# A change to a kernel

A Trainium2 kernel in raw Bass. Each change is traced through the code before it is run; then its result is given, and at the end why.

## The inputs

From the reference program:

~~~python
kernel_name = 'mk_decoder_postln_d2_seqx_r4_4818c7'
~~~

The reference program's inputs, by name, type and shape:

~~~text
x: float32 [32, 128, 256]
ctx_1024: float32 [32, 128, 256]
L0_attn_Wg: float32 [256, 256]
L0_attn_bg: float32 [256]
L0_attn_Wv: float32 [256, 256]
L0_attn_bv: float32 [256]
L0_attn_Wo: float32 [256, 256]
L0_attn_bo: float32 [256]
L0_xattn_Wq: float32 [256, 256]
L0_xattn_bq: float32 [256]
L0_xattn_Wk: float32 [256, 256]
L0_xattn_bk: float32 [256]
L0_xattn_Wv: float32 [256, 256]
L0_xattn_bv: float32 [256]
L0_xattn_Wo: float32 [256, 256]
L0_xattn_bo: float32 [256]
L0_ffn_w_int8: int32 [256, 256]
L0_ffn_weight_scale: float32 []
L0_ffn_bias: float32 [256]
L1_attn_ln_w: float32 [256]
L1_attn_ln_b: float32 [256]
L1_attn_v_w: float32 [512, 256]
L1_attn_v_b: float32 [512]
L1_attn_mx_w: float32 [1152, 256]
L1_attn_mx_b: float32 [1152]
L1_attn_h_w: float32 [256, 512]
L1_attn_h_b: float32 [256]
L1_attn_qk_gamma: float32 [2, 128]
L1_attn_qk_beta: float32 [2, 128]
L1_attn_ema_delta: float32 [256, 16, 1]
L1_attn_ema_alpha: float32 [256, 16, 1]
L1_attn_ema_beta: float32 [256, 16, 1]
L1_attn_ema_gamma: float32 [256, 16]
L1_attn_ema_omega: float32 [256]
L1_attn_rb_alpha: float32 [1, 128]
L1_attn_rb_beta: float32 [1, 128]
L1_xattn_Wq: float32 [1024, 256]
L1_xattn_bq: float32 [1024]
L1_xattn_Wk: float32 [1024, 256]
L1_xattn_bk: float32 [1024]
L1_xattn_Wv: float32 [1024, 256]
L1_xattn_bv: float32 [1024]
L1_xattn_Wo: float32 [256, 1024]
L1_xattn_bo: float32 [256]
L1_ffn_router_w: float32 [8, 256]
L1_ffn_w1: float32 [8, 256, 1024]
L1_ffn_w2: float32 [8, 1024, 256]
~~~

## The kernel

This version passes the check below. Parts that the changes do not touch are left out, as marked.

~~~python
import math
from contextlib import ExitStack
import numpy as np
import concourse.bass as bass
from concourse import mybir
F32 = mybir.dt.float32
BF16 = mybir.dt.bfloat16
I32 = mybir.dt.int32
U32 = mybir.dt.uint32
ALU = mybir.AluOpType
ACT = mybir.ActivationFunctionType
AX = mybir.AxisListType
P = 128
B, S, D = 32, 128, 256
# ... lines 15 to 176 left out
def l0_attn_heads(nc, x_in, gv, va, rn, lno, ln, ident, wo, bo, x_out):
    G = 4
    GUARD = -1e5
    with ExitStack() as stack:
# ... lines 181 to 183 left out
        after = kit.sb("after", [P, P])
# ... lines 185 to 192 left out
        cm = kit.sb("cm", [P, 2, 2, HALF, P])
        wt = kit.sb("wt", [P, 2, HALF, P])
        e = kit.sb("e", [P, 2, 2, HALF, P])
        on3 = kit.sb("on3", [P, 3, HD])
        rd = kit.sb("rd", [P, 2, 2, P])
        et = kit.sb("et", [P, 2, HALF, P])
        st = kit.sb("st", [P, 2, 5, 2, HALF])
        ot = kit.sb("ot", [P, 2, 2, P])
        x, xb = kit.sb("x", [P, 2, D]), kit.sb("xb", [P, 2, D])
        r = kit.sb("r", [P, 2, G, D])
        y = kit.sb("y", [P, G, D])
        stats = kit.sb("stats", [P, 2, 6])
        mv = kit.sb("mv", [P, 2, G, 2])
        lnm = kit.sb("lnm", [P, 2, 4, G])
        neg, half, eps = (kit.sb(n, [P, G]) for n in ("neg", "half", "eps"))
        ps_s = kit.ps("ps_s", [P, 4, 2, 2, P])
        ps_e = [kit.ps(f"ps_e{i}", [P, 4, P]) for i in range(2)]
        ps_a = [kit.ps(f"ps_a{u}", [P, 4, P]) for u in range(2)]
        names = ("w_loaded", "zeroed", "one_set", "set", "after_cut", "guard_set", "identb_set", "parted", "l_padded", "r_padded", "transposed", "ops_copied",
                 "scored", "tanh_done", "corr_done", "corr_masked", "rows_summed", "denom_done", "inv_done", "inv_summed",
                 "suminv_done", "fit_done", "weighted", "exped", "e_transposed", "et_copied",
                 "applied", "inverted", "divided", "multiplied", "x_biased", "residual_done", "stats_done", "mv_done", "ln_step", "ln_done", "normed")
        (w_loaded, zeroed, one_set, set_, after_cut, guard_set, identb_set, parted, l_padded, r_padded, transposed, ops_copied,
         scored, tanh_done, corr_done, corr_masked, rows_summed, denom_done, inv_done, inv_summed,
         suminv_done, fit_done, weighted, exped, e_transposed, et_copied,
         applied, inverted, divided, multiplied, x_biased, residual_done, stats_done, mv_done, ln_step, ln_done, normed) = (kit.sem(n) for n in names)
        x_loaded = [kit.sem(f"x_loaded{b}") for b in range(2)]
        stored = [kit.sem(f"stored{t}") for t in range(G)]
        def walk(steps):
            for s in range(-2, TILES + 8):
                for lag, g in steps:
                    if 0 <= s - lag < TILES:
                        g(s - lag)
        def flat(a):
            return a.rearrange("p u h -> p (u h)")
        def last_of_group(g):
            return lambda n: g(n // G) if n % G == G - 1 else None
        with nc.Block() as block:
            @block.gpsimd
            def _(pool):
                pool.memset(lpad[:, :, :, :], 0.0).then_inc(zeroed, 1)
                pool.memset(rpad[:, :, :, :], 0.0).then_inc(zeroed, 1)
                pool.memset(ones[:, :], 1.0).then_inc(set_, 1)
                pool.memset(on3[:, 0:3:2, :], 1.0).then_inc(parted, 1)
                pool.memset(on3[:, 1, :], 0.0).then_inc(parted, 1)
                pool.memset(after[:, :], 0.0).then_inc(zeroed, 1)
                pool.memset(half[:, :], -0.5).then_inc(set_, 1)
                pool.memset(neg[:, :], -1.0).then_inc(set_, 1)
                pool.memset(eps[:, :], LN_EPS).then_inc(set_, 1)
                pool.wait_ge(zeroed, 3)
                pool.affine_select(out=after[:, :], in_=after[:, :], compare_op=ALU.is_ge, fill=-1e30, base=0,
                                   pattern=[[-1, P]], channel_multiplier=1).then_inc(after_cut, 1)
                pool.memset(lpad[:, :, :, HD + 1:HD + 2], 1.0).then_inc(one_set, 1)
                pool.memset(rpad[:, :, :, HD:HD + 1], 1.0).then_inc(one_set, 1)
                pool.wait_ge(after_cut, 1)
                pool.wait_ge(one_set, 2)
                pool.wait_ge(set_, 4)
                def pads(n):
                    slot_free(pool, transposed, n, 2, 2)
                    pool.tensor_tensor(lpad[:, n % 2, :, 0:HD], gv[:, n, :].rearrange("p (h d) -> p h d", d=HD), spread(rn[:, n, :], HD), ALU.mult)
                    pool.tensor_copy(lpad[:, n % 2, :, HD:HD + 1], lno[:, n, :].unsqueeze(2)).then_inc(l_padded, 1)
                    pool.tensor_copy(rpad[:, n % 2, :, HD + 1:HD + 2], ln[:, n, :].unsqueeze(2)).then_inc(r_padded, 1)
                def mask_corr(n, u):
                    item_done(pool, corr_done, 2 * n + u)
                    slot_free(pool, weighted, 2 * n + u, 4)
                    pool.tensor_tensor(cm[:, n % 2, u, :, :], c[:, u, :, :], after[:, :].unsqueeze(1).to_broadcast([P, HALF, P]),
                                       ALU.add).then_inc(corr_masked, 1)
                def bias_x(n):
                    if n == 0:
                        pool.wait_ge(w_loaded, 32)
                    item_done(pool, x_loaded[n % 2], n // 2, 16)
                    slot_free(pool, residual_done, n, 2)
                    pool.tensor_tensor(xb[:, n % 2, :], x[:, n % 2, :], b_o[:, :], ALU.add).then_inc(x_biased, 1)
                def roots(g):
                    item_done(pool, mv_done, g, G)
                    slot_free(pool, normed, g, 2, G)
                    pool.tensor_tensor(lnm[:, g % 2, 2, :], mv[:, g % 2, :, 1], eps[:, :], ALU.add).then_inc(ln_step, 1)
                    pool.wait_ge(ln_step, 3 * g + 1)
                    pool.tensor_tensor(lnm[:, g % 2, 0, :], lnm[:, g % 2, 2, :], half[:, :], ALU.pow).then_inc(ln_step, 1)
                    pool.wait_ge(ln_step, 3 * g + 2)
# ... lines 273 to 280 stand in the diff
                sp.dma_start(b_o[:, :], bcast(bo)).then_inc(w_loaded, 16)
                def load(n):
                    slot_free(sp, x_biased, n, 2)
                    sp.dma_start(x[:, n % 2, :], x_in[n, :, :]).then_inc(x_loaded[n % 2], 16)
                def store(n):
                    item_done(sp, normed, n)
                    sp.dma_start(x_out[n, :, :], y[:, n % G, :]).then_inc(stored[n % G], 16)
                unrolled(TILES, [(0, load), (8, store)])
                for t in range(G):
                    sp.wait_ge(stored[t], 16 * TILES // G)
            @block.vector
            def _(dve):
                def small(i):
                    return ps_a[0][:, i, 0:H]
                def correlate(n, u):
                    i = 2 * n + u
                    item_done(dve, tanh_done, i)
                    slot_free(dve, corr_masked, i, 2)
                    slot_free(dve, rows_summed, n, 1)
                    dve.scalar_tensor_tensor(out=c[:, u, :, :].rearrange("p (r g) k -> p r g k", g=2),
                                             in0=f[:, u, :, :].rearrange("p (r g) k -> p r g k", g=2),
                                             scalar=1.0, in1=ps_s[:, :, :, 0, :], op0=ALU.add, op1=ALU.mult).then_inc(corr_done, 1)
                def weigh(n, u):
                    i = 2 * n + u
                    item_done(dve, fit_done, n)
                    item_done(dve, corr_masked, i)
                    slot_free(dve, exped, i, 2)
                    dve.tensor_tensor(wt[:, u, :, :], cm[:, n % 2, u, :, :], spread(small(3)[:, HALF * u:HALF * u + HALF], P), ALU.mult).then_inc(weighted, 1)
                def row_sums(n):
                    item_done(dve, corr_done, 2 * n + 1)
                    dve.tensor_reduce(st[:, n % 2, 0, :, :], c[:, :, :, :], AX.X, ALU.add).then_inc(rows_summed, 1)
                    item_done(dve, rows_summed, n)
                    if n + 1 < TILES:
                        dve.wait_ge(ops_copied, 2 * (n + 1) + 1)
                    dve.tensor_scalar(small(1), flat(st[:, n % 2, 0, :, :]), 0.25 / S, 1.0, ALU.mult, ALU.add).then_inc(denom_done, 1)
                    item_done(dve, denom_done, n)
                    slot_free(dve, inv_summed, n, 2)
                    dve.reciprocal(flat(st[:, n % 2, 1, :, :]), small(1)).then_inc(inv_done, 1)
                def fitness(n):
                    item_done(dve, inv_summed, n)
                    dve.reciprocal(small(2), small(0)).then_inc(suminv_done, 1)
                    item_done(dve, suminv_done, n)
                    dve.scalar_tensor_tensor(out=small(3), in0=flat(st[:, n % 2, 1, :, :]), scalar=0.25, in1=small(2),
                                             op0=ALU.mult, op1=ALU.mult).then_inc(fit_done, 1)
                def divide(n):
                    item_done(dve, applied, n)
                    slot_free(dve, divided, n, 2)
                    dve.reciprocal(rd[:, n % 2, :, :], ps_e[0][:, 2:4, :]).then_inc(inverted, 1)
                    item_done(dve, inverted, n)
                    slot_free(dve, multiplied, n, 2)
                    dve.tensor_tensor(ot[:, n % 2, :, :], ps_e[0][:, 0:2, :], rd[:, n % 2, :, :], ALU.mult).then_inc(divided, 1)
                def residual(n):
                    g, t = n // G, n % G
                    item_done(dve, multiplied, n)
                    item_done(dve, x_biased, n)
                    slot_free(dve, normed, n, 2 * G)
                    dve.tensor_tensor(r[:, g % 2, t, :], ps_e[1][:, 0:2, :].rearrange("p a b -> p (a b)"), xb[:, n % 2, :],
                                      ALU.add).then_inc(residual_done, 1)
                    item_done(dve, residual_done, n)
                    slot_free(dve, mv_done, n, 2)
                    dve.bn_stats(stats[:, n % 2, :], r[:, g % 2, t, :]).then_inc(stats_done, 1)
# ... lines 342 to 348 stand in the diff
                pe.wait_ge(identb_set, 1)
                pe.wait_ge(guard_set, 1)
                pe.wait_ge(set_, 4)
                def transposes(n):
                    item_done(pe, l_padded, n)
                    item_done(pe, r_padded, n)
                    for u in range(2):
                        slot_free(pe, ops_copied, 2 * n + u, 2)
                        if u == 0:
                            slot_free(pe, weighted, n, 2, 2)
                        for g in range(2):
                            at = slice(HALF * u + 4 * g, HALF * u + 4 * g + 4)
                            pe.transpose(ps_a[u][:, g, :], lpad[:, n % 2, at, :].rearrange("p r d -> p (r d)"), ident[:, :])
                            last = pe.transpose(ps_a[u][:, 2 + g, :], rpad[:, n % 2, at, :].rearrange("p r d -> p (r d)"), ident[:, :])
                        last.then_inc(transposed, 1)
                def score(n, u):
                    i = 2 * n + u
                    item_done(pe, ops_copied, i)
                    slot_free(pe, corr_done, i, 1)
                    for g in range(2):
                        for q in range(4):
                            pe.matmul(ps_s[:, q, g, 0, :], ops[32 * q:32 * q + HD, n % 2, u, g, :],
                                      ops[32 * q:32 * q + HD, n % 2, u, g, :], start=True, stop=True)
                    for q in range(4):
                        pe.matmul(ps_s[:, q, :, 1, :], identb[:, :], guardb[:, :, :], start=True, stop=False)
                    for g in range(2):
                        for q in range(4):
                            last = pe.matmul(ps_s[:, q, g, 1, :], ops[32 * q:32 * q + 32, n % 2, u, g, :],
                                             ops[32 * q:32 * q + 32, n % 2, u, 2 + g, :], start=False, stop=g == 1)
                    last.then_inc(scored, 1)
                def sum_inverse(n):
                    item_done(pe, inv_done, n)
                    if n + 1 < TILES:
                        pe.wait_ge(ops_copied, 2 * (n + 1) + 1)
                    pe.matmul(ps_a[0][:, 0, 0:H], ones[:, :], flat(st[:, n % 2, 1, :, :]), start=True, stop=True).then_inc(inv_summed, 1)
                def transpose_e(n, j):
                    i = 4 * n + j
                    item_done(pe, exped, 2 * n + j // 2)
                    if j == 0:
                        slot_free(pe, divided, n, 1)
                    elif j == 1:
                        slot_free(pe, residual_done, n, 1)
                    else:
                        pe.wait_ge(et_copied, i - 1)
                    for h in range(4):
                        last = pe.transpose(ps_e[j % 2][:, h, :], e[:, n % 2, j // 2, 4 * (j % 2) + h, :], ident[:, :])
                    last.then_inc(e_transposed, 1)
                def apply(n):
                    if n == 0:
                        pe.wait_ge(parted, 2)
                    item_done(pe, et_copied, n, 4)
                    for u in range(2):
                        for odd in range(2):
                            for j in range(4):
                                g, q = j // 2, 2 * (j % 2) + odd
                                pe.matmul(ps_e[0][32 * j:32 * j + 32, u, :],
                                                 va[:, n, 4 * u + j, odd:odd + 2, :].rearrange("p a d -> p (a d)"),
                                                 et[:, u, 2 * q + g, :], start=odd == 0, stop=odd == 1)
                        for odd in range(2):
                            for j in range(4):
                                g, q = j // 2, 2 * (j % 2) + odd
                                last = pe.matmul(ps_e[0][32 * j:32 * j + 32, 2 + u, :], on3[:, odd:odd + 2, :].rearrange("p a d -> p (a d)"),
                                                 et[:, u, 2 * q + g, :], start=odd == 0, stop=odd == 1)
                    last.then_inc(applied, 1)
                def multiply(n):
                    if n == 0:
                        pe.wait_ge(w_loaded, 32)
                    item_done(pe, divided, n)
                    item_done(pe, et_copied, n, 4)
                    for k in range(2):
# ... lines 419 to 427 stand in the diff
                act.wait_ge(after_cut, 1)
                act.activation(guardb[:, :, :], after[:, :].unsqueeze(1).to_broadcast([P, 2, P]), ACT.Copy, scale=GUARD / -1e30).then_inc(guard_set, 1)
                def copy_ops(n):
                    for u in range(2):
                        i = 2 * n + u
                        item_done(act, transposed, i)
                        slot_free(act, scored, i, 4)
                        act.activation(ops[:, n % 2, u, :, :], ps_a[u][:, :, :], ACT.Copy).then_inc(ops_copied, 1)
                def guard(n, u):
                    i = 2 * n + u
                    item_done(act, scored, i)
                    slot_free(act, corr_done, i, 2)
                    act.activation(f[:, u, :, :].rearrange("p (r g) k -> p r g k", g=2), ps_s[:, :, :, 1, :], ACT.Tanh, scale=0.5).then_inc(tanh_done, 1)
                def exponentials(n, u):
                    i = 2 * n + u
                    item_done(act, weighted, i)
                    slot_free(act, e_transposed, i, 4, 2)
                    act.activation(e[:, n % 2, u, :, :], wt[:, u, :, :], ACT.Exp).then_inc(exped, 1)
                def copy_et(n):
                    slot_free(act, applied, n, 1)
                    for j in range(4):
                        item_done(act, e_transposed, 4 * n + j)
                        act.activation(et[:, j // 2, 4 * (j % 2):4 * (j % 2) + 4, :], ps_e[j % 2][:, :, :], ACT.Copy).then_inc(et_copied, 1)
                def normalise(n):
                    g, t = n // G, n % G
                    item_done(act, ln_done, g)
# ... lines 454 to 460 stand in the diff
        self.stats = kit.sb("ln_stats", [P, 2, 6])
        self.mv = kit.sb("ln_mv", [P, 2, 2])
        self.ve = kit.sb("ln_ve", [P, 2, 1])
        self.rstd = kit.sb("ln_rstd", [P, 2, 1])
        self.half = kit.sb("ln_half", [P, 1])
        self.spare = kit.sb("ln_spare", [P, 1])
        self.eps = kit.sb("ln_eps", [P, 1])
        self.half_set = kit.sem("ln_half_set")
        self.stats_done, self.mv_done = kit.sem("ln_stats_done"), kit.sem("ln_mv_done")
        self.ve_done, self.rstd_done = kit.sem("ln_ve_done"), kit.sem("ln_rstd_done")
    def preset(self, pool):
        pool.memset(self.half[:, :], -0.5).then_inc(self.half_set, 1)
        pool.memset(self.eps[:, :], LN_EPS).then_inc(self.half_set, 1)
        pool.wait_ge(self.half_set, 2)
    def statistics(self, dve, r, n, u, normed):
        dve.bn_stats(self.stats[:, u, :], r).then_inc(self.stats_done, 1)
        item_done(dve, self.stats_done, n)
        slot_free(dve, normed, n, 2)
        if type(n) is not int:
            dve.memset(self.spare[:, :], 0.0)
        dve.bn_aggr(self.mv[:, u, :], self.stats[:, u, :]).then_inc(self.mv_done, 1)
    def root(self, pool, n, u, normed):
        item_done(pool, self.mv_done, n)
        pool.tensor_tensor(self.ve[:, u, :], self.mv[:, u, 1:2], self.eps[:, :], ALU.add).then_inc(self.ve_done, 1)
        item_done(pool, self.ve_done, n)
        slot_free(pool, normed, n, 2)
        pool.tensor_tensor(self.rstd[:, u, :], self.ve[:, u, :], self.half[:, :], ALU.pow).then_inc(self.rstd_done, 1)
    def apply(self, dve, out, r, n, u, normed):
        item_done(dve, self.rstd_done, n)
        dve.tensor_scalar(out, r, self.mv[:, u, 0:1], self.rstd[:, u, :], ALU.subtract, ALU.mult).then_inc(normed, 1)
def attention_output(nc, name, att, w, bo, x_in, x_out):
    feats = att.shape[2]
    chunks = feats // P
    with ExitStack() as stack:
        kit = Kit(nc, stack, name)
        ident = kit.sb("ident", [P, P])
        wo = kit.sb("wo", [P, chunks, D])
        bias = kit.sb("bias", [P, D])
        a = kit.sb("a", [P, 2, feats])
        at = kit.sb("at", [P, 2, feats])
        x = kit.sb("x", [P, 2, D])
        xb = kit.sb("xb", [P, 2, D])
        r = kit.sb("r", [P, 2, D])
        y = kit.sb("y", [P, 2, D])
        ps_t = [kit.ps(f"ps_t{u}", [P, feats]) for u in range(2)]
        ps_y = [kit.ps(f"ps_y{u}", [P, D]) for u in range(2)]
        w_loaded, b_loaded, made = kit.sem("w_loaded"), kit.sem("b_loaded"), kit.sem("ident_made")
        a_loaded = [kit.sem(f"a_loaded{u}") for u in range(2)]
        x_loaded = [kit.sem(f"x_loaded{u}") for u in range(2)]
        stored = [kit.sem(f"stored{u}") for u in range(2)]
        transposed, at_copied, projected = kit.sem("transposed"), kit.sem("at_copied"), kit.sem("projected")
        x_biased, residual_done, normed = kit.sem("x_biased"), kit.sem("residual_done"), kit.sem("normed")
        norm = NormSteps(kit)
        with nc.Block() as block:
            @block.sync
            def _(sp):
                sp.dma_start(wo[:, :, :], w.rearrange("(k p) n -> p k n", p=P)).then_inc(w_loaded, 16)
                sp.dma_start(bias[:, :], bcast(bo)).then_inc(b_loaded, 16)
                def load(k, u):
                    n = 2 * k + u
                    slot_free(sp, transposed, n, 2)
                    sp.dma_start(a[:, u, :], att[n, :, :]).then_inc(a_loaded[u], 16)
                    slot_free(sp, x_biased, n, 2)
                    sp.dma_start(x[:, u, :], x_in[n, :, :]).then_inc(x_loaded[u], 16)
                pipeline(sp, TILES // 2, 2, [(0, load)])
            @block.tensor
            def _(pe):
                pe.wait_ge(made, 2)
                def transposes(k, u):
                    n = 2 * k + u
                    item_done(pe, a_loaded[u], k, 16)
                    slot_free(pe, at_copied, n, 2)
                    for c in range(chunks):
                        last = pe.transpose(ps_t[u][:, c * P:(c + 1) * P], a[:, u, c * P:(c + 1) * P], ident[:, :])
                    last.then_inc(transposed, 1)
                def project(k, u):
                    n = 2 * k + u
                    if type(n) is int and n == 0:
                        pe.wait_ge(w_loaded, 16)
                    item_done(pe, at_copied, n)
# ... lines 541 to 561 left out
            def _(pool):
# ... lines 563 to 565 left out
                def bias_x(k, u):
# ... lines 567 to 572 left out
                pipeline(pool, TILES // 2, 2, [(1, root), (0, bias_x)])
            @block.vector
            def _(dve):
                def residual(k, u):
# ... lines 577 to 583 left out
                def apply(k, u):
                    n = 2 * k + u
                    slot_free(dve, stored[u], k, 1, 16)
                    norm.apply(dve, y[:, u, :], r[:, u, :], n, u, normed)
                pipeline(dve, TILES // 2, 2, [(0, residual), (1, apply)])
        kit.clear_semaphores()
def l0_xattn(nc, x_in, ctx, wq, wk, wv, wo, bq, bk, bv, bo, parity, x_out):
    G = 4
    NG, GP, PAIRS = TILES // G, G * P, H // 2
    with ExitStack() as stack:
# ... lines 594 to 639 left out
        def walk(steps):
            for s in range(-G, TILES + 8):
                for lag, count, f in steps:
                    if 0 <= s - lag < count:
                        f(s - lag)
        def at_part(i, f):
            return (i - G, TILES, lambda n: f(n // G) if n % G == 0 else None)
        with nc.Block() as block:
            @block.gpsimd
            def _(pool):
# ... lines 650 to 662 left out
                def bias_x(g):
# ... lines 664 to 674 left out
                def roots(g):
# ... lines 676 to 684 left out
                walk([(1, TILES, scale_e), at_part(5, bias_x), (G + 3, TILES, lambda n: roots(n // G) if n % G == 0 else None)])
# ... lines 686 to 713 left out
            def _(pe):
# ... lines 715 to 751 left out
                def score(n):
                    g, t = n // G, n % G
                    if n == 0:
                        pe.wait_ge(band_ready, 1)
                        pe.wait_ge(made_b, 1)
                    item_done(pe, k_biased, g, 4)
                    for u in range(2):
                        slot_free(pe, shifted, 2 * n + u, 2)
                        for q in range(2):
                            pe.matmul(ps_s[u][:, q, :, :], identb[:, :], bandb[:, :, :], start=True, stop=False)
                        for c in range(2):
                            for q in range(2):
                                at = slice(32 * (2 * u + q), 32 * (2 * u + q) + 32)
                                last = pe.matmul(ps_s[u][:, q, 2 * c:2 * c + 2, :], qt[at, g % 2, c, t * P:(t + 1) * P],
                                                 kt[at, g % 2, c, :, t * P:(t + 1) * P], start=False, stop=c == 1)
                        last.then_inc(scored, 1)
                def transpose_e(n):
                    for j in range(4):
                        item_done(pe, e_scaled, 2 * n + j // 2)
                        if j == 0:
                            slot_free(pe, ot_copied, n, 1)
                        elif j == 1:
                            slot_free(pe, residual_done, n, 2)
                        else:
                            pe.wait_ge(et_copied, 4 * n + j - 1)
                        for i in range(4):
                            last = pe.transpose(ps_e[j % 2][:, i, :], en[:, n % 2, j // 2, 4 * (j % 2) + i, :], ident[:, :])
                        last.then_inc(e_transposed, 1)
                def apply(n):
# ... lines 781 to 789 left out
                def multiply(n):
# ... lines 791 to 799 left out
                walk([(0, TILES, score), (2, TILES, transpose_e), at_part(0, transposes), at_part(1, project_q), at_part(2, project_k),
                      at_part(3, project_v), (2, TILES, apply), (3, TILES, multiply)])
            @block.scalar
            def _(act):
# ... lines 804 to 825 left out
                def exponentials(n):
                    slot_free(act, e_scaled, n, 2, 2)
                    for u in range(2):
                        item_done(act, shifted, 2 * n + u)
                        act.activation(e[:, n % 2, u, :, :], sx[:, u, :, :], ACT.Exp, scale=HD ** -0.5).then_inc(exped, 1)
                def copy_et(n):
# ... lines 832 to 839 left out
                def normalise(n):
# ... lines 841 to 845 left out
                walk([(2, TILES, copy_et), at_part(0, copy_xct), at_part(1, bias_q), at_part(2, bias_k), (0, TILES, exponentials),
                      (2, TILES, copy_ot), (8, TILES, normalise)])
            @block.vector
            def _(dve):
# ... lines 850 to 878 left out
                def residual(n):
# ... lines 880 to 891 left out
                walk([(0, TILES, shift), (1, TILES, sums), at_part(3, bias_v), (3, TILES, residual)])
        kit.clear_semaphores()
def l0_ffn(nc, x_in, w_int, w_scale, bias_row, ln_w, ln_b, x_out, xn_out):
# ... lines 895 to 897 left out
    with ExitStack() as stack:
# ... lines 899 to 939 left out
        with nc.Block() as block:
# ... lines 941 to 971 left out
            def _(pool):
# ... lines 973 to 981 left out
                def bias_x(g):
# ... lines 983 to 990 left out
                def roots(g):
# ... lines 992 to 1014 left out
                for s in range(NG + 2):
                    if s < NG:
                        rms(s)
                        bias_x(s)
                    if 0 <= s - 1 < NG:
                        roots(s - 1)
# ... lines 1021 to 1023 left out
            def _(act):
# ... lines 1025 to 1036 left out
                def apply(g):
# ... lines 1038 to 1045 left out
                for s in range(1, NG + 2):
# ... lines 1047 to 1050 left out
                    if 0 <= s - 2 < NG:
                        apply(s - 2)
            @block.tensor
            def _(pe):
# ... lines 1055 to 1063 left out
                def multiply(g):
# ... lines 1065 to 1071 left out
                for s in range(NG):
                    transposes(s)
                    multiply(s)
            @block.vector
            def _(dve):
# ... lines 1077 to 1103 left out
                def residual(g):
# ... lines 1105 to 1130 left out
                for s in range(NG + 2):
                    if s < NG:
                        statistics(s)
                    if 0 <= s - 1 < NG:
                        residual(s - 1)
# ... lines 1136 to 1247 left out
def mega_attn(nc, x_in, xn_in, mx_in, m, x_out):
# ... lines 1249 to 1251 left out
    with ExitStack() as stack:
# ... lines 1253 to 1316 left out
        with nc.Block() as block:
# ... lines 1318 to 1370 left out
            def _(act):
# ... lines 1372 to 1399 left out
                def copy_et(g):
# ... lines 1401 to 1410 left out
                for g in range(NG + 1):
# ... lines 1412 to 1416 left out
                    if g < NG:
# ... lines 1418 to 1420 left out
                        copy_et(g)
# ... lines 1422 to 1424 left out
            def _(dve):
# ... lines 1426 to 1517 left out
                def apply(g):
# ... lines 1519 to 1523 left out
                for g in range(NG + 2):
# ... lines 1525 to 1528 left out
                    if 0 <= g - 2:
                        apply(g - 2)
# ... lines 1531 to 1540 left out
            def _(pe):
# ... lines 1542 to 1571 left out
                def score(g):
                    item_done(pe, qk_done, g)
                    slot_free(pe, et_copied, g, 1)
                    for t in range(G):
                        last = pe.matmul(ps_s[:, t, :], qt[:, t * P:(t + 1) * P], kt[:, t * P:(t + 1) * P], start=True, stop=True)
                    last.then_inc(scored, 1)
# ... lines 1578 to 1596 left out
                def transpose_e(g):
                    item_done(pe, e_scaled, g)
                    for t in range(G):
                        last = pe.transpose(ps_s[:, t, :], en[:, t, :], ident[:, :])
                    last.then_inc(e_transposed, 1)
# ... lines 1602 to 1633 left out
                for g in range(NG + 1):
                    if g < NG:
                        project_z(g)
                        project_v(g)
                        score(g)
# ... lines 1639 to 1649 left out
def l1_xattn(nc, x_in, ctx, w, att_out):
# ... lines 1651 to 1657 left out
    with ExitStack() as stack:
# ... lines 1659 to 1688 left out
        with nc.Block() as block:
# ... lines 1690 to 1711 left out
            def _(pe):
# ... lines 1713 to 1736 left out
                def score(n, t, b, j, s):
                    item_done(pe, qk_biased, n)
                    slot_free(pe, shifted, n, 1)
                    for c in range(2):
                        for r in range(2):
                            last = pe.matmul(ps_s[:, r, c, :], qkt[W * r:W * r + W, s, 0, c, :],
                                             qkt[W * r:W * r + W, s, 1, c, :], start=True, stop=True)
                    last.then_inc(scored, 1)
                def transpose_e(n, t, b, j, s):
                    item_done(pe, exped, n)
                    slot_free(pe, et_copied, n, 1)
                    for h in range(QH):
                        last = pe.transpose(ps_e[:, h, :], e[:, s, h, :], ident[:, :])
                    last.then_inc(e_transposed, 1)
                def apply(n, t, b, j, s):
# ... lines 1752 to 1759 left out
                pipeline(pe, rounds, 2 * UNITS, [(3, per_unit8(transpose_e)), (0, per_tile8(transposes)), (2, per_unit8(score)),
                                                 (1, per_unit8(project)), (3, per_unit8(apply))])
            @block.scalar
            def _(act):
# ... lines 1764 to 1768 left out
                def exponentials(n, t, b, j, s):
                    item_done(act, shifted, n)
                    slot_free(act, e_transposed, n, 2)
                    act.activation(e[:, s, :, :], sx[:, s, :, :], ACT.Exp, scale=W ** -0.5).then_inc(exped, 1)
                def copy_et(n, t, b, j, s):
# ... lines 1774 to 1776 left out
                pipeline(act, rounds, 2 * UNITS, [(3, per_unit8(copy_et)), (0, per_tile8(copy_xct)), (2, per_unit8(exponentials))])
            @block.vector
            def _(dve):
# ... lines 1780 to 1798 left out
                def normalise(n, t, b, j, s):
# ... lines 1800 to 1805 left out
                pipeline(dve, rounds, 2 * UNITS, [(2, per_unit8(shift)), (1, per_unit8(add_bias)), (3, per_unit8(normalise))])
# ... lines 1807 to 1830 left out
        before = kit.sb("before", [P, EXPERTS, EXPERTS])
# ... lines 1832 to 1989 left out
def moe_experts(nc, w12, acc, gate, slot, expert, xs, xs_zeroed, ys, x_out):
    FC, Q, WB, XB, HB, YB = FFN // P, GROUP // P, 6, 4, 4, 4
    W2 = 2 * FFN
    with ExitStack() as stack:
# ... lines 1994 to 2020 left out
        with nc.Block() as block:
# ... lines 2022 to 2106 left out
            def _(dve):
# ... lines 2108 to 2133 left out
                def apply(t):
# ... lines 2135 to 2140 left out
                unrolled(TILES, [(0, combine), (YB + 2, apply)])
# ... lines 2142 to 2233 left out
~~~

## The check

Each version is built for the chip and then run in the instruction-level simulator with its race detector on. The run must end, and the outputs must be finite and agree with the reference within bounds. A version can fail by a data race, a semaphore race, a deadlock, NaN or inf, wrong values, a read of memory that it has not written, or a refusal by the build. The simulator fills memory that was never written with NaN and refuses most reads of bytes that still belong to an earlier tile. The race detector takes semaphore waits and drains, with what follows from them, as order. Queue order serves between TensorE's matmuls and transposes, except in the row-tile case below; on another engine it does not order a compute instruction's write after an earlier compute instruction's read, whatever the distance. It also counts as data races, when nothing orders them, two engines on one PSUM bank and 32-partition quadrant, reads included; two matmuls from different row tiles of one tiling mode into one bank and quadrant; and two Pool instructions in which different Q7 cores both read or both write the same 16 partitions, the cores being counted from each operand's start partition. A wait on an engine's compute instruction covers its earlier compute instructions. Most reads of SBUF or PSUM bytes last written under another tensor's name are refused, padding included.

## Change 1, to the kernel above

~~~diff
--- before.py
+++ after.py
@@ -273,8 +273,7 @@
                     pool.tensor_tensor(lnm[:, g % 2, 3, :], mv[:, g % 2, :, 0], lnm[:, g % 2, 0, :], ALU.mult).then_inc(ln_step, 1)
                     pool.wait_ge(ln_step, 3 * g + 3)
                     pool.tensor_tensor(lnm[:, g % 2, 1, :], lnm[:, g % 2, 3, :], neg[:, :], ALU.mult).then_inc(ln_done, 1)
-                walk([(0, lambda n: mask_corr(n, 0)), (-2, pads), (0, lambda n: mask_corr(n, 1)), (2, bias_x),
-                      (4, last_of_group(roots))])
+                walk([(4, last_of_group(roots)), (3, bias_x), (0, lambda n: mask_corr(n, 0)), (-1, pads), (0, lambda n: mask_corr(n, 1))])
             @block.sync
             def _(sp):
                 sp.dma_start(w_o[:, :, :], wo.rearrange("(k p) n -> p k n", p=P)).then_inc(w_loaded, 16)
@@ -342,7 +341,7 @@
                     item_done(dve, stats_done, n)
                     slot_free(dve, ln_done, g, 2)
                     dve.bn_aggr(mv[:, g % 2, t, :], stats[:, n % 2, :]).then_inc(mv_done, 1)
-                walk([(0, lambda n: correlate(n, 0)), (1, lambda n: weigh(n, 0)), (1, lambda n: weigh(n, 1)), (0, lambda n: correlate(n, 1)), (3, residual), (0, row_sums),
+                walk([(0, lambda n: correlate(n, 0)), (3, residual), (1, lambda n: weigh(n, 0)), (1, lambda n: weigh(n, 1)), (0, lambda n: correlate(n, 1)), (0, row_sums),
                       (2, divide), (0, fitness)])
             @block.tensor
             def _(pe):
@@ -419,9 +418,9 @@
                         last = pe.matmul(ps_e[1][:, 0:2, :].rearrange("p a b -> p (a b)"), ot[:, n % 2, k, :], w_o[:, k, :],
                                          start=k == 0, stop=k == 1)
                     last.then_inc(multiplied, 1)
-                walk([(0, lambda n: score(n, 1)), (3, multiply), (-1, transposes), (2, lambda n: transpose_e(n, 0)),
-                      (2, lambda n: transpose_e(n, 1)), (-1, lambda n: score(n, 0)), (2, lambda n: transpose_e(n, 2)),
-                      (2, lambda n: transpose_e(n, 3)), (0, sum_inverse), (2, apply)])
+                walk([(3, multiply), (0, lambda n: score(n, 1)), (2, lambda n: transpose_e(n, 0)), (2, lambda n: transpose_e(n, 1)),
+                      (2, lambda n: transpose_e(n, 2)), (2, lambda n: transpose_e(n, 3)), (-1, transposes), (2, apply), (-1, lambda n: score(n, 0)),
+                      (0, sum_inverse)])
             @block.scalar
             def _(act):
                 act.activation(identb[:, :], ident[:, :], ACT.Copy).then_inc(identb_set, 1)
@@ -454,7 +453,8 @@
                     slot_free(act, stored[t], g, 1, 16)
                     act.activation(y[:, t, :], r[:, g % 2, t, :], ACT.Identity, scale=lnm[:, g % 2, 0, t:t + 1],
                                    bias=lnm[:, g % 2, 1, t:t + 1]).then_inc(normed, 1)
-                walk([(0, lambda n: guard(n, 1)), (1, lambda n: exponentials(n, 0)), (1, lambda n: exponentials(n, 1)), (-1, copy_ops), (2, copy_et), (-1, lambda n: guard(n, 0)), (7, normalise)])
+                walk([(0, lambda n: guard(n, 1)), (2, copy_et), (7, normalise), (-1, copy_ops), (1, lambda n: exponentials(n, 0)),
+                      (1, lambda n: exponentials(n, 1)), (-1, lambda n: guard(n, 0))])
         kit.clear_semaphores()
 class NormSteps:
     def __init__(self, kit):
~~~

### Trace

1. The hunks, in order. Hunk 1 reorders the Pool `walk`: `roots` moves first, `bias_x` goes from lag 2 to 3, and `pads` from lag -2 to -1 (xb, lpad/rpad, cm, lnm). Hunk 2 moves `residual` ahead of `weigh` on Vector (r, ps_e[1]). Hunk 3 reorders PE: `multiply` first, the four `transpose_e` together, `transposes` after them, `apply` before `score(n,0)` (ps_s, ps_e, ps_a). Hunk 4 reorders Activation: `copy_et` and `normalise` go early, the exponentials go after `copy_ops`. No instruction, operand, shape or buffer changes.

2. Helpers and bounds. `Kit`, `item_done`, `slot_free` and `unrolled` are in left-out lines. From their use, `item_done(e, s, n, k)` waits for k*(n+1), and `slot_free(e, s, n, b, k)` waits for k*(n-b+1) once n >= b. TILES is taken as 32. `walk` runs s from -2 to 39; the largest lag, 7, puts n=31 at s=38 and the smallest, -1, starts at s=-1. Nothing is cut off.

3. Queues at step s.
Pool: roots(ending s-4), bias(s-3), mask(s,0), pads(s+1), mask(s,1).
Vector: corr(s,0), residual(s-3), weigh(s-1,0), weigh(s-1,1), corr(s,1), row_sums(s), divide(s-2), fitness(s).
PE: multiply(s-3), score(s,1), te(s-2,0..3), transposes(s+1), apply(s-2), score(s+1,0), sum_inverse(s).
Activation: guard(s,1), copy_et(s-2), normalise(s-7), copy_ops(s+1), exp(s-1,0), exp(s-1,1), guard(s+1,0).

4. Startup. At s=-1, pads(0) feeds transposes(0), then copy_ops(0), score(0,0) and guard(0,0), none with a slot wait on an unissued item. At s=0, corr(0,0) waits for `tanh_done` 1, which that guard gives; score(0,1) waits for `corr_done` 1. mask(0,0) follows, then pads(1), transposes(1), copy_ops(1). The later `pads` is still ahead of its reader.

5. Can a middle step s=10 deadlock? multiply(7) needs divide(7) and et_copied 32, both from step 9. corr(10,0) needs guard(10,0) and mask(9,0), step 9. residual(7) needs multiply(7) and bias(7), each at the head of its queue. score(10,1) needs corr_done 21, the first Vector item. guard(10,1) follows. te(8,0) needs exp(8,0) and divide(7), step 9; te(8,1) needs residual_done 8, given by residual(7). te(8,2) does `pe.wait_ge(et_copied, i - 1)`, i=34, so 33: copy_et(8)'s first copy, behind only guard(10,1), whose score precedes te in PE. The four in a row therefore drain.

6. The rest of step 10. transposes(11) needs pads(11), behind mask(10,0), which needs corr_done 21 and weighted 17 (tile 8). It also needs weighted 20, weigh(9,1), which needs only fit 9, mask(9,1) and exp(8,1), all of step 9. copy_ops(11) follows copy_et(8) and normalise(3). corr(10,1) needs guard(10,1) and mask(9,1). score(11,0) needs corr_done 22 and copy_ops. row_sums(10) waits for ops_copied 23, then sum_inverse(10), divide(8), fitness(10), mask(10,1), guard(11,0). The sequence completes.

7. `normalise` early: can it wait on something later? Tile s-7 at the earliest is tile 4g with s=4g+7, and roots(g) comes at exactly that Pool step, at its head, needing `mv_done` through tile s-4, from Vector step s-1. It also needs the store of tile s-11, SP iteration s-3, where load(s-3) precedes it and needs bias(s-5), Pool step s-2. No cycle.

8. bias_x at lag 3 and SP: load(n) needs bias(n-2), Pool step n+1; bias(n) comes at step n+3. The store before load(n) is tile n-9, normalised at step n-2. xb's slot wait is on residual(n-2), done a step before bias(n)'s n+3. Only one load per `x_loaded[b]` is in flight because the next waits on `x_biased`.

9. PSUM banks in ps_e. The Trainium skill's PSUM page makes any two engines on one bank and quadrant an error, so each handoff needs a wait. ps_e[1]: multiply waits for `item_done(pe, et_copied, n, 4)`, which covers Activation's reads; te(s-2,1) waits for residual_done. ps_e[0]: te(s-2,0) waits for divided, te(.,2) for copy 0, apply for all four copies, divide for applied. Every change of owner has a wait.

10. ps_s. score(s,1) waits corr(s,0), whose own `tanh_done` wait covers guard(s,0); score(s+1,0) waits corr(s,1). The `scored` order stays 2s+1, 2s+2, so copy_ops thresholds keep their meaning. New PE neighbours of the 32-row `score` matmuls write ps_e or ps_a, never ps_s, so no new row-tile pair shares a bank.

11. ps_a[0] holds both transposes and the small tiles. transposes(s+1) waits weighted 2s, after the last read of tile s-1's small(3). copy_ops(s+1) then reads; row_sums(s) waits `ops_copied` 2(s+1)+1 before writing small(1). sum_inverse(s) waits `inv_done`, covering Vector's earlier accesses, and the same ops_copied. Ordered.

12. Tail suspicion: at s=31 there is no transposes(32), and exp(30) is now behind copy_et(29), so a PE wait on et_copied no longer implies weigh(30). Is fitness(31)'s write of small(3) ordered after weigh(30,1)'s read? Queue order on Vector does not supply it. `item_done(dve, corr_done, 2 * n + 1)` in row_sums(31) waits for 64, the increment of corr(31,1), issued after weigh(30,1); a wait on an engine's compute instruction covers its earlier compute instructions. Ordered. sum_inverse(31)'s write follows through inv_done.

13. Other buffers whose order the move could have carried implicitly. e: the exponentials wait e_transposed 4(n-2)+2 or +4. wt: exped i-2. cm: weighted i-3. c: corr_masked and rows_summed. f: corr_done i-2. et: applied. ot: multiplied. lnm: normed. r: normed n-7. lpad/rpad: transposed. ops: scored i-3, so copy_ops(s+1,0) needs score(s-1,0), passed. Each wait is explicit and sits in the function moved.

14. Weighing. All changes are order only; no cycle shows, and each reused byte or bank keeps an explicit wait. Riskiest is te(s-2,1) overwriting ps_e[1] in the step where residual(s-3) reads it; `slot_free(pe, residual_done, n, 1)` closes it. The forecast is a pass, with residual doubt in the unseen helpers.

Verdict before the run: it passes the check (chance of passing: 93 in 100).

### Result

The version passed the check. It also gave the right result on a Trainium2 chip.

## Why change 1 passed

A near version failed with a data race:

~~~text
RaceCondition: Single-core race (core 0)
READ(l0ah_e) without proper synchronization with prior op WRITE(l0ah_e) which is Activation instruction #371, but this READ is only synchronized with Activation instructions through #370.
Prior Instruction I-7586 : ACT Activation wait:S[l0ah_e_transposed]>=114 out=[dt.float32@l0ah_e_set:[[4096, 128], [1, 1024]]] in=[dt.float32@l0ah_wt_set:[[2048, 128], [1, 1024]], 0, 1, 0] func=ActivationFunctionType.Exp  update:S[l0ah_exped]++1
[cut]
~~~

From that version to this one:

~~~diff
--- before.py
+++ after.py
@@ -342,5 +342,5 @@
                     slot_free(dve, ln_done, g, 2)
                     dve.bn_aggr(mv[:, g % 2, t, :], stats[:, n % 2, :]).then_inc(mv_done, 1)
-                walk([(0, lambda n: correlate(n, 0)), (3, residual), (1, lambda n: weigh(n, 1)), (1, lambda n: weigh(n, 0)), (0, lambda n: correlate(n, 1)), (0, row_sums),
+                walk([(0, lambda n: correlate(n, 0)), (3, residual), (1, lambda n: weigh(n, 0)), (1, lambda n: weigh(n, 1)), (0, lambda n: correlate(n, 1)), (0, row_sums),
                       (2, divide), (0, fitness)])
             @block.tensor
@@ -454,6 +454,6 @@
                     act.activation(y[:, t, :], r[:, g % 2, t, :], ACT.Identity, scale=lnm[:, g % 2, 0, t:t + 1],
                                    bias=lnm[:, g % 2, 1, t:t + 1]).then_inc(normed, 1)
-                walk([(0, lambda n: guard(n, 1)), (2, copy_et), (7, normalise), (-1, copy_ops), (1, lambda n: exponentials(n, 1)),
-                      (1, lambda n: exponentials(n, 0)), (-1, lambda n: guard(n, 0))])
+                walk([(0, lambda n: guard(n, 1)), (2, copy_et), (7, normalise), (-1, copy_ops), (1, lambda n: exponentials(n, 0)),
+                      (1, lambda n: exponentials(n, 1)), (-1, lambda n: guard(n, 0))])
         kit.clear_semaphores()
 class NormSteps:
~~~

The reorder could most easily have broken where a count stands for one particular half. `exped` is one counter over both halves, and `transpose_e` waits by index: `item_done(pe, exped, 2 * n + j // 2)`. For j = 0, 1, which read half 0, that means 2n+1 increments. This holds only if the exponentials increment in the order u = 0, u = 1, which this version keeps: `(1, lambda n: exponentials(n, 0))` comes before `exponentials(n, 1)`, and `weigh` likewise on Vector.

The near version swapped both pairs. Its increment 2n+1 then came from half 1, so in the last two tiles `transpose_e(n, 0)` could read half 0 while the Activation that writes it was unfinished. For n up to 29, `score(n + 2, 1)` stands ahead of it in the PE queue and waits through `corr_done` and `tanh_done` for `guard(n + 2, 0)`, issued after both exponentials, which covers the write; tiles 30 and 31 have no such guard. The message fits: a READ of `l0ah_e` synchronised only through Activation #370, while the write is #371, an Exp over all 1024 elements of one half. Its wait `l0ah_e_transposed>=114` equals 4(n-2)+2 at n = 30, the threshold for i = 2n, so this is half 0 of tile 30, issued second there. The reader is likely `transpose_e(30, 0)`; the cut message does not name it.

The other moved functions carry their own waits, as at `slot_free(pe, residual_done, n, 1)`.

The trace in hindsight. The forecast was right. Steps 5, 9, 11 and 12 decide it: the four transposes drain, and the ps_e and ps_a banks change owner through waits. Recounted at s=10: `corr_done` 21, `et_copied` 33 for i=34, weighted 17 and 20, `ops_copied` 23 all hold. No conclusion is false, but two details are. Step 8 puts residual(n-2) a step before bias(n)'s n+3; at lag 3 it runs at n+1, two steps before. Step 13 gives `wt` as exped i-2 and `f` as corr_done i-2 beside thresholds such as weighted i-3; `slot_free` with 2 makes both thresholds i-1, for item i-2.

Step 13 lists `e` only for reuse ("e: the exponentials wait e_transposed 4(n-2)+2 or +4"). It does not test that `exped` counts in half order, which is the place the near version broke; step 3's queue shows the order but draws nothing from it.

Step 2 guessed the helpers and TILES; the threshold 114 in the message agrees with its `slot_free` formula. The pass settles step 14's doubt about the unseen helpers in the simulator.

To carry over. When steps of a software pipeline are reordered and one semaphore counts both halves of a tile, check that the increments still come in the index order that each waiter's threshold assumes.
